# A change to a kernel

A Trainium2 kernel in raw Bass. Each change is traced through the code before it is run; then its result is given, and at the end why.

## The inputs

From the reference program:

~~~python
kernel_name = 'mk_flamingo_gated_d1_seqx_r4_e0b8fb'
~~~

The reference program's inputs, by name, type and shape:

~~~text
x: float32 [8, 512, 512]
ctx_2048: float32 [8, 1601, 512]
mask_BxS2_bk0: bool [8, 1601]
g_xattn: float32 [1]
g_ffn: float32 [1]
L0_ffn_w_gate: float32 [2048, 512]
L0_ffn_w_up: float32 [2048, 512]
L0_ffn_w_down: float32 [512, 2048]
~~~

## The kernel

This version passes the check below.

~~~python
from contextlib import ExitStack
import concourse.bass as bass
from concourse import mybir
F32 = mybir.dt.float32
F32R = mybir.dt.float32r
BF16 = mybir.dt.bfloat16
I32 = mybir.dt.int32
U8 = mybir.dt.uint8
ALU = mybir.AluOpType
ACT = mybir.ActivationFunctionType
AX = mybir.AxisListType
NB = 8
NT = 4
T = NB * NT
D = 512
DC = D // 128
M = 1601
NS = 13
HEAD = M - 12 * 128
I = 2048
EPS = 1e-5
SCALE = float(D) ** -0.5
NEG = 1e30
MAGIC = 12582912.0
GUESS = 1597463007.0
RING = 16
KR = 4
NW = 7
ROUND_POOL = (2, 3, 9, 10)
ABS_DVE = (2, 3, 7)
class Sem:
    def __init__(self, h):
        self.h, self.n = h, 0
class Queues:
    def __init__(self, names):
        self.q = {n: [] for n in names}
        self.open = {n: [] for n in names}
        self.live = {}
    def op(self, eng, fn, waits=(), inc=None, by=1):
        def run(e):
            for s, v in waits:
                if v > 0:
                    e.wait_ge(s.h, v)
            ins = fn(e)
            if inc is not None:
                ins.then_inc(inc.h, by)
        self.q[eng].append(run)
        if inc is not None:
            inc.n += by
    def plain(self, eng, fn):
        self.q[eng].append(fn)
    def begin(self, eng, j):
        def run(e):
            cm = e.If(self.live[eng] > j)
            cm.__enter__()
            self.open[eng].append(cm)
        self.q[eng].append(run)
    def other(self, eng, body):
        def close(e):
            self.open[eng].pop().__exit__(None, None, None)
            cm = e.Else()
            cm.__enter__()
            self.open[eng].append(cm)
        def end(e):
            self.open[eng].pop().__exit__(None, None, None)
        self.q[eng].append(close)
        body()
        self.q[eng].append(end)
def flamingo(nc, x, ctxt, mask, gx, gf, wg_d, wu_d, wd_d, ident_d, lower_d, slots_d, rows_d, out):
    ctx_rows = ctxt.rearrange("b m d -> (b m) d")
    x_t = x.rearrange("b (t p) d -> b p t d", p=128)
    out_t = out.rearrange("b (t p) d -> (b t) p d", p=128)
    with ExitStack() as ctx:
        def sb(name, shape, dt):
            return ctx.enter_context(nc.sbuf_tensor(name, shape, dt))
        def sem(name):
            return Sem(ctx.enter_context(nc.semaphore(name)))
        xr = sb("xr", [128, RING, D], F32)
        wg = sb("wg", [128, 16, DC, 128], BF16)
        wu = sb("wu", [128, 16, DC, 128], BF16)
        S = sb("S", [128, NS, 512], F32)
        kr = sb("kr", [128, KR, D], F32)
        xT = sb("xT", [128, 2, DC, 512], F32R)
        kh = sb("kh", [128, 2, D], F32R)
        kl = sb("kl", [128, 2, D], F32R)
        rowc = sb("rowc", [1, NB * NS], F32)
        wqn = sb("wqn", [128, 2, 2048], BF16)
        dg = sb("dg", [128, NT, 128], F32)
        xa = sb("xa", [128, D], F32)
        xn = sb("xn", [128, 2, D], F32)
        h = sb("h", [128, 2, 2048], F32)
        sg = sb("sg", [128, 2, 512], F32)
        xq = sb("xq", [128, D], BF16)
        xqT = sb("xqT", [128, 2, DC, 128], BF16)
        ident = sb("ident", [128, 128], F32)
        ones = sb("ones", [128, 128], F32)
        mk = sb("mk", [104, 128], U8)
        fl = sb("fl", [104, 1], F32)
        slotc = sb("slotc", [128, NS], F32)
        mT = sb("mT", [128, NB, NS], F32)
        pf = sb("pf", [128, 2, NB, NS], F32)
        bias = sb("bias", [128, NB * NS], F32)
        rI = sb("rI", [1, NB * NS], I32)
        nI = sb("nI", [1, NB], I32)
        vld = sb("vld", [128, NB], F32)
        g2 = sb("g2", [1, 2], F32)
        tg = sb("tg", [128, 2], F32)
        mrun = sb("mrun", [128, 512], F32)
        acc = sb("acc", [128, 512], F32)
        bmx = sb("bmx", [128, NT], F32)
        bst = sb("bst", [128, NT, 6], F32)
        mv = sb("mv", [128, 3, NT, 2], F32)
        nw = sb("nw", [128, 3, NT], F32)
        rst = sb("rst", [128, 3, NT], F32)
        nb = sb("nb", [128, 3, NT], F32)
        fo = sb("fo", [128, 2, NT], F32)
        wacc = sb("wacc", [128, 12], F32)
        wsum = sb("wsum", [128, 3], F32)
        wtot = sb("wtot", [128, 3], F32)
        ws = sb("ws", [128, 3], F32)
        winv = sb("winv", [128, 3], F32)
        am = sb("am", [128, T], F32)
        xs = sb("xs", [128, T], F32)
        xi = sb("xi", [128, T], F32)
        sg_ = sb("sg_", [128, T, 2], F32)
        hp = sb("hp", [128, T, 4], F32)
        hm = sb("hm", [128, T], F32)
        hs = sb("hs", [128, T], F32)
        hi = sb("hi", [128, T], F32)
        hf = sb("hf", [128, T], F32)
        magic = sb("magic", [128, 2], F32)
        tick = sb("tick", [128, 1], F32)
        P = ctx.enter_context(nc.psum_tensor("P", [128, 8, 512], F32))
        with ExitStack() as part:
            scr = part.enter_context(nc.sbuf_tensor("scr", [128, 2048], F32))
            stw = part.enter_context(nc.sbuf_tensor("stw", [128, 2, 2048], F32))
            junk = part.enter_context(nc.sbuf_tensor("junk", [128, 2048], BF16))
            stq = part.enter_context(nc.sbuf_tensor("stq", [128, 2048], F32))
        with ExitStack() as part:
            pp = part.enter_context(nc.sbuf_tensor("pp", [128, 4, 512], F32R))
            wd = part.enter_context(nc.sbuf_tensor("wd", [128, 16, D], BF16))
            hqT = part.enter_context(nc.sbuf_tensor("hqT", [128, 2, 16, 128], BF16))
            hq = part.enter_context(nc.sbuf_tensor("hq", [128, 2048], BF16))
        xTh, xTl = xT[:, 0], xT[:, 1]
        kTh = kh[:, :, :].rearrange("p r (c n) -> p r c n", c=DC)
        kTl = kl[:, :, :].rearrange("p r (c n) -> p r c n", c=DC)
        Sf = S[:, :, :].rearrange("p a b -> p (a b)")
        ph, pl = pp[:, 0:2], pp[:, 2:4]
        EM = scr[:, 0:(NB - 1) * NS * NS]
        pm, mS, rS = (scr[:, 1200 + 104 * u:1304 + 104 * u] for u in range(3))
        fb = Sf[0:104, 4608:4736]
        mkf = Sf[0:104, 4736:4864]
        lower = Sf[0:104, 4864:5072]
        O = [0, 2, 1, 3]
        ST, TB, SUM, DB = [5, 7], 6, 7, 6
        QT, KTB = [5, 7], [4, 3]
        c_in, c_mk0, c_mk, c_g = sem("c_in"), sem("c_mk0"), sem("c_mk"), sem("c_g")
        c_one = sem("c_one")
        c_v, c_pe = sem("c_v"), sem("c_pe")
        c_tab, c_row, c_tg = sem("c_tab"), sem("c_row"), sem("c_tg")
        s_x = [sem(f"s_x{b}") for b in range(NB)]
        s_wl = [sem(f"s_wl{c}") for c in range(NW)]
        s_ab, s_ad, s_ws, s_wa, s_wr, s_wp, s_wm, s_wq, s_vw = (
            sem(n) for n in ("s_ab", "s_ad", "s_ws", "s_wa", "s_wr", "s_wp", "s_wm", "s_wq", "s_vw"))
        s_wt = [[sem(f"s_wt{m}{r}") for r in range(2)] for m in range(3)]
        s_st_, s_pn, s_rs = sem("s_st_"), sem("s_pn"), sem("s_rs")
        s_xn = sem("s_xn")
        s_kt, s_h, s_l = sem("s_kt"), sem("s_h"), sem("s_l")
        s_k1 = [sem(f"s_k1_{j}") for j in range(NS)]
        s_k2 = [sem(f"s_k2_{j}") for j in range(NS)]
        s_qk, s_ss, s_tt, s_mx = (sem(n) for n in ("s_qk", "s_ss", "s_tt", "s_mx"))
        s_bx, s_dg, s_bm = sem("s_bx"), sem("s_dg"), sem("s_bm")
        s_kc, s_kn, s_sub, s_ex, s_pc, s_p, s_pv = (
            sem(n) for n in ("s_kc", "s_kn", "s_sub", "s_ex", "s_pc", "s_p", "s_pv"))
        s_fi, s_fin, s_tk = sem("s_fi"), sem("s_fin"), sem("s_tk")
        s_a0, s_ac, s_su, s_pt = sem("s_a0"), sem("s_ac"), sem("s_su"), sem("s_pt")
        b_v, b_xn, b_xi, b_xr, b_xq = (sem(n) for n in ("b_v", "b_xn", "b_xi", "b_xr", "b_xq"))
        b_xt = [sem(f"b_xt{i}") for i in range(2)]
        b_g, b_u, b_sg, b_hh, b_hp, b_hm, b_hr, b_hq = (
            sem(n) for n in ("b_g", "b_u", "b_sg", "b_hh", "b_hp", "b_hm", "b_hr", "b_hq"))
        b_ht = [sem(f"b_ht{i}") for i in range(2)]
        b_hz = sem("b_hz")
        b_d, b_y = sem("b_d"), sem("b_y")
        s_out = [sem(f"s_out{b}") for b in range(NB)]
        Q = Queues(["sp", "act", "dve", "pe", "pool"])
        op = Q.op
        def tile(i):
            return xr[:, i % RING, :]
        def load_x(b):
            waits = [(s_wq, 9)] if b == 2 else [(s_wq, 12)] if b == 3 else [(s_out[b - 4], 16 * NT)] if b >= 4 else []
            s = NT * b % RING
            op("sp", lambda e: e.dma_start(xr[:, s:s + NT, :], x_t[b]), waits=waits, inc=s_x[b], by=16)
        op("sp", lambda e: e.dma_start(ident[:, :], ident_d), inc=c_in, by=16)
        load_x(0)
        op("sp", lambda e: e.dma_start(lower[:, :], lower_d), inc=c_in, by=16)
        op("sp", lambda e: e.dma_start(slotc[:, :], slots_d), inc=c_in, by=16)
        op("sp", lambda e: e.dma_start(rowc[:, :], rows_d), inc=c_in, by=16)
        places = [stw[:, 0], xr[:, 8:12, :].rearrange("p t d -> p (t d)"), h[:, 1], stq[:, :],
                  xr[:, 12:16, :].rearrange("p t d -> p (t d)"), stw[:, 1], h[:, 0]]
        def stage(k):
            return places[k % NW]
        def load_chunk(k):
            m, c = divmod(k, 4)
            dst = stage(k)
            if m < 2:
                w = (wg_d, wu_d)[m][512 * c:512 * c + 512, :].rearrange("(t p) d -> p t d", p=128)
                dst = dst.rearrange("p (t d) -> p t d", t=4)
            else:
                w = wd_d[128 * c:128 * c + 128, :]
            op("sp", lambda e: e.dma_start(dst, w), waits=[(s_wq, k - NW + 1)], inc=s_wl[k % NW], by=16)
        for k in range(5):
            load_chunk(k)
        op("pool", lambda e: e.memset(mk[:, :], 0), inc=c_mk0)
        op("pool", lambda e: e.memset(ones[:, :], 1.0), inc=c_one)
        op("pool", lambda e: e.memset(magic[:, 0:1], MAGIC), inc=c_one)
        op("pool", lambda e: e.memset(magic[:, 1:2], -MAGIC), inc=c_one)
        op("act", lambda e: e.dma_start(mk[0:96, :],
                                        mask[:, HEAD:M].rearrange("b (c m) -> b c m", m=128)),
           waits=[(c_mk0, 1)], inc=c_mk, by=16)
        op("act", lambda e: e.dma_start(mk[96:104, 0:HEAD], mask[:, 0:HEAD]), inc=c_mk, by=16)
        op("act", lambda e: e.dma_start(g2[:, 0:1], gx.rearrange("(a n) -> a n", a=1)), inc=c_g, by=16)
        op("act", lambda e: e.dma_start(g2[:, 1:2], gf.rearrange("(a n) -> a n", a=1)), inc=c_g, by=16)
        def tables():
            def dv(fn, waits=()):
                op("dve", fn, waits=list(waits) + [(c_v, c_v.n)], inc=c_v)
            dv(lambda e: e.tensor_copy(mkf[:, :], mk[:, :]), [(c_mk, 32)])
            dv(lambda e: e.tensor_reduce(fl[:, :], mkf[:, :], AX.X, ALU.max))
            dv(lambda e: e.tensor_scalar(fb, ones[0:104, :], fl[:, 0:1], None, ALU.mult), [(c_one, 1)])
            op("pe", lambda e: e.transpose(P[:, 2, 0:104], mkf[:, :], ident[0:104, 0:104]),
               waits=[(c_v, 3), (c_in, 64)], inc=c_pe)
            op("pe", lambda e: e.matmul(P[:, 0, 0:208], fb, lower[:, :], start=True, stop=True), inc=c_pe)
            op("pe", lambda e: e.matmul(P[:, 1, 0:2], ones[0:1, :], g2[:, :], start=True, stop=True),
               waits=[(c_g, 32)], inc=c_pe)
            op("act", lambda e: e.activation(tg[:, :], P[:, 1, 0:2], ACT.Tanh), waits=[(c_pe, 3)], inc=c_tg)
            dv(lambda e: e.tensor_copy(mT[:, :, 0:12], P[:, 2, 0:96].rearrange("p (b c) -> p b c", b=NB)), [(c_pe, 1)])
            dv(lambda e: e.tensor_copy(mT[:, :, 12], P[:, 2, 96:104]))
            dv(lambda e: e.tensor_copy(pf[:, :, :, :], P[:, 0, 0:208].rearrange("p (a b c) -> p a b c", a=2, b=NB)),
               [(c_pe, 2)])
            dv(lambda e: e.tensor_scalar(vld[:, :], pf[:, 0, :, 12], 1.0, tg[:, 0:1], ALU.min, ALU.mult), [(c_tg, 1)])
            dv(lambda e: e.tensor_copy(nI[:, :], pf[0:1, 0, :, 12]))
            dv(lambda e: e.tensor_tensor(pf[:, 0], pf[:, 0], pf[:, 1], ALU.mult))
        def slots(p, lo, hi):
            n = hi - lo
            return (pf[0:p, 0, lo:hi].unsqueeze(2).broadcast_to([p, n, NS, NS]),
                    slotc[0:p, :].unsqueeze(1).unsqueeze(3).broadcast_to([p, n, NS, NS]),
                    EM[0:p, 0:n * NS * NS].rearrange("p (b j c) -> p b j c", b=n, j=NS))
        def rows(lo, hi, waits=()):
            def dv(fn, waits=()):
                op("dve", fn, waits=list(waits) + [(c_v, c_v.n)], inc=c_v)
            place, slot, same = slots(1, lo, hi)
            n, f = hi - lo, rS[0:1, 0:NS * (hi - lo)]
            first = rowc[0:1, NS * lo:NS * hi].rearrange("p (b c) -> p b c", b=n).unsqueeze(2)
            dv(lambda e: e.tensor_tensor(same, place, slot, ALU.is_equal), waits)
            dv(lambda e: e.tensor_tensor(same, same, first.broadcast_to([1, n, NS, NS]), ALU.mult))
            dv(lambda e: e.tensor_reduce(f, same.rearrange("p b j c -> p (b j) c"), AX.X, ALU.add))
            op("dve", lambda e: e.tensor_copy(rI[:, NS * lo:NS * hi], f), waits=[(c_v, c_v.n)], inc=c_row)
        def mask_bias(lo, hi, waits=()):
            def dv(fn, waits=()):
                op("dve", fn, waits=list(waits) + [(c_v, c_v.n)], inc=c_v)
            _, slot, same = slots(128, lo, hi)
            n, used, m = hi - lo, pm[:, 0:NS * (hi - lo)].rearrange("p (b c) -> p b c", b=hi - lo), mS[:, 0:NS * (hi - lo)]
            dv(lambda e: e.tensor_tensor(used, pf[:, 0, lo:hi], mT[:, lo:hi, :], ALU.mult), [(c_row, c_row.n), *waits])
            dv(lambda e: e.tensor_tensor(same, used.unsqueeze(2).broadcast_to([128, n, NS, NS]), slot, ALU.is_equal))
            dv(lambda e: e.tensor_reduce(m, same.rearrange("p b j c -> p (b j) c"), AX.X, ALU.add))
            op("dve", lambda e: e.tensor_scalar(bias[:, NS * lo:NS * hi], m, 1.0, NEG, ALU.subtract, ALU.mult),
               waits=[(c_v, c_v.n)], inc=c_tab)
        def load_live(eng, b):
            def run(e):
                e.wait_ge(c_row.h, 1)
                Q.live[eng] = e.value_load(nI[0:1, b:b + 1], min_val=0, max_val=NS)
            Q.plain(eng, run)
        def fill(eng, sems, count):
            def run(e):
                e.drain().then_inc(sems[0].h, count)
                for s in sems[1:]:
                    e.sem_inc(s.h, count)
            Q.plain(eng, run)
        def stats_tile(i, ready):
            op("dve", lambda e: e.bn_stats(bst[:, i % NT, :], tile(i)),
               waits=ready + ([(s_st_, s_st_.n)] if i % NT == 0 else []), inc=s_st_)
        def stats_merge(r, lo=0, hi=NT):
            for t in range(lo, hi):
                waits = [(s_st_, s_st_.n)] if t == lo else []
                op("dve", lambda e, t=t: e.bn_aggr(mv[:, r, t, :], bst[:, t, :]),
                   waits=waits + ([(s_rs, s_rs.n)] if t == 0 else []), inc=s_st_)
            return s_st_.n
        def stats_end(r, done, used, lo=0, hi=NT):
            def pn(fn, waits=None, inc=None):
                op("pool", fn, waits=[(s_pn, s_pn.n)] if waits is None else waits, inc=inc or s_pn)
            v, y, a = (nw[:, u, lo:hi] for u in range(3))
            pn(lambda e: e.tensor_scalar(v, mv[:, r, lo:hi, 1], EPS, None, ALU.add), [(s_st_, done), (s_rs, s_rs.n)] + used)
            pn(lambda e: e.tensor_scalar(y.bitcast(I32), v.bitcast(I32), -0.5, GUESS, ALU.mult, ALU.add))
            for it in range(3):
                pn(lambda e: e.tensor_tensor(a, y, y, ALU.mult))
                pn(lambda e: e.tensor_tensor(a, a, v, ALU.mult))
                pn(lambda e: e.tensor_scalar(a, a, -0.5, 1.5, ALU.mult, ALU.add))
                if it < 2:
                    pn(lambda e: e.tensor_tensor(y, y, a, ALU.mult))
                else:
                    pn(lambda e: e.tensor_tensor(rst[:, r, lo:hi], y, a, ALU.mult))
            pn(lambda e: e.tensor_tensor(a, rst[:, r, lo:hi], mv[:, r, lo:hi, 0], ALU.mult))
            pn(lambda e: e.tensor_scalar(nb[:, r, lo:hi], a, -1.0, None, ALU.mult), inc=s_rs)
            return s_rs.n
        ln1, ln2 = {}, {}
        merged = {}
        def stats1(b, t, end=True):
            stats_tile(NT * b + t, [(s_x[b], 16)])
            if t == NT - 1:
                merged[b] = stats_merge(0)
                if end:
                    stats1_end(b)
        def stats1_end(b):
            ln1[b] = stats_end(0, merged[b], [(s_xn, s_xn.n)])
        def stats2(b, t, parts=(NT,)):
            stats_tile(NT * b + t, [(s_fin, NT * b + t + 1)])
            if t + 1 in parts:
                r, lo = 1 + b % 2, max([p for p in parts if p <= t], default=0)
                n = stats_end(r, stats_merge(r, lo, t + 1), [(b_xn, NT * (b - 1))], lo, t + 1)
                ln2.update({(b, u): n for u in range(lo, t + 1)})
        def summed(k):
            return (s_ad, ABS_DVE.index(k) + 1) if k in ABS_DVE else (s_ab, k + 1 - sum(d < k for d in ABS_DVE))
        def weight_abs(k):
            ready = [(s_wl[k % NW], 16 * (k // NW + 1))]
            if k in ABS_DVE:
                op("dve", lambda e: e.tensor_reduce(wacc[:, k:k + 1], stage(k), AX.X, ALU.add,
                                                    apply_absolute_value=True), waits=ready, inc=s_ad)
            else:
                op("act", lambda e: e.activation(junk[:, :], stage(k), ACT.Abs, accum_out=wacc[:, k:k + 1]),
                   waits=ready + [(s_ab, s_ab.n)], inc=s_ab)
        def weight_scale(m):
            op("dve", lambda e: e.tensor_reduce(wsum[:, m:m + 1], wacc[:, 4 * m:4 * m + 4], AX.X, ALU.add),
               waits=[summed(4 * m + c) for c in range(4)], inc=s_ws)
            op("pool", lambda e: e.partition_all_reduce(wtot[:, m:m + 1], wsum[:, m:m + 1], 128,
                                                        bass.bass_isa.ReduceOp.add),
               waits=[(s_ws, m + 1)], inc=s_wa)
        def weight_steps(m):
            op("dve", lambda e: e.tensor_scalar(ws[:, m:m + 1], wtot[:, m:m + 1], 2.0 ** -20, EPS, ALU.mult, ALU.add),
               waits=[(s_wa, m + 1)], inc=s_vw)
            op("dve", lambda e: e.reciprocal(winv[:, m:m + 1], ws[:, m:m + 1]), waits=[(s_vw, s_vw.n)], inc=s_vw)
            if m == 2:
                op("dve", lambda e: e.tensor_scalar(ws[:, 2:3], ws[:, 2:3], tg[:, 1:2], None, ALU.mult),
                   waits=[(c_tg, 1), (s_vw, s_vw.n)], inc=s_vw)
        def turned(k):
            m, c = divmod(k, 4)
            return s_wt[m][c % 2], 16 * (c // 2 + 1)
        def all_turned(m):
            return [turned(4 * m + 2), turned(4 * m + 3)]
        def rounded(k):
            return (s_wp, ROUND_POOL.index(k) + 1) if k in ROUND_POOL else (s_wr, k + 1 - sum(d < k for d in ROUND_POOL))
        def weight_round(k):
            waits = [(s_vw, 2 * (k // 4) + 2), (c_one, 3), summed(k)]
            step = winv[:, k // 4:k // 4 + 1]
            if k in ROUND_POOL:
                op("pool", lambda e: e.tensor_scalar(stage(k), stage(k), step, MAGIC, ALU.mult, ALU.add), waits=waits, inc=s_wp)
            else:
                op("act", lambda e: e.activation(stage(k), stage(k), ACT.Identity, bias=magic[:, 0:1], scale=step),
                   waits=waits, inc=s_wr)
        def weight_quant(k):
            m, c = divmod(k, 4)
            w = wqn[:, k % 2, :]
            op("dve", lambda e: e.tensor_scalar(w, stage(k), MAGIC, -1.0, ALU.subtract, ALU.max),
               waits=[rounded(k)] + ([turned(k - 2)] if k >= 2 else []), inc=s_wm)
            op("dve", lambda e: e.tensor_scalar(w, w, 1.0, None, ALU.min), waits=[(s_wm, k + 1)], inc=s_wq)
            if m < 2:
                dst = (wg, wu)[m][:, 4 * c:4 * c + 4].rearrange("p t c i -> p (t c) i")
            else:
                dst = wd[:, :, 128 * c:128 * c + 128]
            op("sp", lambda e: e.dma_start_transpose(dst, w), waits=[(s_wq, k + 1)], inc=turned(k)[0], by=16)
            if k + NW < 10:
                load_chunk(k + NW)
        def turn_blocks(src, bank, waits):
            def tr(e):
                for c in range(DC):
                    ins = e.transpose(P[:, bank, 128 * c:128 * c + 128], src[:, 128 * c:128 * c + 128], ident[:, :])
                return ins
            op("pe", tr, waits=waits + [(c_in, 64)], inc=s_kt)
        def split_high(bank, dst_h, waits):
            ps = P[:, bank, :].rearrange("p (c n) -> p c n", c=DC)
            op("act", lambda e: e.activation(dst_h, ps, ACT.Copy), waits=[(s_kt, s_h.n + 1)] + waits, inc=s_h)
        def split_low(bank, dst_h, dst_l):
            ps = P[:, bank, :].rearrange("p (c n) -> p c n", c=DC)
            op("dve", lambda e: e.tensor_tensor(dst_l, ps, dst_h.bitcast(F32), ALU.subtract),
               waits=[(s_h, s_l.n + 1)], inc=s_l)
        def query_norm(b, t):
            op("act", lambda e: e.activation(xa[:, :], tile(NT * b + t), ACT.Identity, bias=nb[:, 0, t:t + 1],
                                             scale=rst[:, 0, t:t + 1]),
               waits=[(s_rs, ln1[b]), (s_kt, s_kt.n)], inc=s_xn)
        def query_turn(b, t, fi=0):
            turn_blocks(xa[:, :], QT[t % 2], [(s_xn, s_xn.n), (s_l, s_kt.n - 1 if t else s_kt.n), (s_ss, NS * b),
                                              (s_fi, fi)])
        def query_high(b, t):
            split_high(QT[t % 2], xTh[:, :, 128 * t:128 * t + 128], [(s_qk, NS * b)])
        def query_low(b, t):
            split_low(QT[t % 2], xTh[:, :, 128 * t:128 * t + 128], xTl[:, :, 128 * t:128 * t + 128])
        def fill_loads(sems, b, j, high):
            def run(e):
                for s in sems[j:high]:
                    if b:
                        e.wait_ge(s.h, 16 * b)
                    e.sem_inc(s.h, 16)
            Q.plain("sp", run)
        def load_rows(b, j, waits, s):
            def run(e):
                e.wait_ge(c_row.h, 2 if b else 1)
                for w, v in waits:
                    if v > 0:
                        e.wait_ge(w.h, v)
                row = e.value_load(rI[0:1, NS * b + j:NS * b + j + 1], min_val=0, max_val=NB * M - 128)
                e.dma_start(kr[:, j % KR, :], ctx_rows[bass.ds(row, 128), :]).then_inc(s.h, 16)
            Q.plain("sp", run)
        def loads(b, low, high, waits, sems):
            load_live("sp", b)
            def one(j):
                load_rows(b, j, waits(j), sems[j])
            def tail(eng, j):
                if j < high:
                    fill_loads(sems, b, j, high)
            if low == 0:
                one(0)
            nest(["sp"], one, tail, max(low, 1), high)
        def nest(engines, body, tail, low=1, high=NS):
            for j in range(low, high):
                for e_ in engines:
                    Q.begin(e_, j)
                body(j)
            for e_ in engines:
                tail(e_, high)
            for j in range(high - 1, low - 1, -1):
                for e_ in engines:
                    Q.other(e_, lambda: tail(e_, j))
        turned_before = [0]
        def scores(b):
            n0 = NS * b
            at = {}
            def room(j):
                return [(s_kt, at["k"] + j - KR + 1) if j >= KR else (s_kn, n0)]
            def turn(j):
                if j == 0:
                    at["k"] = s_kt.n
                waits = [(s_k1[j], 16 * (b + 1)), (s_l, at["k"] + j - 1 if j >= 2 else turned_before[0]), (b_y, NT * (b - 2))]
                if j == 1:
                    waits.append((b_hh, b_hh.n))
                turn_blocks(kr[:, j % KR, :], KTB[j % 2], waits)
            def parts(j):
                split_high(KTB[j % 2], kTh[:, j % 2], [(s_qk, n0 + j - 1) if j >= 2 else (s_pv, n0)])
                split_low(KTB[j % 2], kTh[:, j % 2], kTl[:, j % 2])
            def qk(j):
                base = at["k"]
                def run(e):
                    k = 0
                    for c in range(DC):
                        for kk, xx in ((kTh, xTh), (kTh, xTl), (kTl, xTh)):
                            ins = e.matmul(P[:, ST[j % 2], :], kk[:, j % 2, c, :], xx[:, c, :],
                                           start=(k == 0), stop=(k == 3 * DC - 1))
                            k += 1
                    return ins
                op("pe", run, waits=[(s_l, base + j + 1), (s_ss, n0 + max(j - 1, 0)), (s_fi, s_fi.n)], inc=s_qk)
            def store(j):
                op("act", lambda e: e.activation(S[:, j, :], P[:, ST[j % 2], :], ACT.Identity,
                                                 bias=bias[:, n0 + j:n0 + j + 1], scale=SCALE),
                   waits=[(s_qk, n0 + j + 1), (s_p, n0), (s_ac, n0), (c_tab, min(b + 1, 3))], inc=s_ss)
            def peak(j):
                if j == 0:
                    op("dve", lambda e: e.tensor_copy(mrun[:, :], S[:, 0, :]),
                       waits=[(s_ss, n0 + 1), (s_tt, b)], inc=s_mx)
                else:
                    op("dve", lambda e: e.tensor_tensor(mrun[:, :], mrun[:, :], S[:, j, :], ALU.max),
                       waits=[(s_ss, n0 + j + 1), (s_mx, n0 + j)], inc=s_mx)
            def tail(eng, j):
                if eng == "pe":
                    qk(j - 1)
                    sems = [s_kt, s_qk]
                elif eng == "act":
                    store(j - 1)
                    sems = [s_h, s_ss]
                elif eng == "dve":
                    peak(j - 1)
                    sems = [s_l, s_mx]
                if j < NS:
                    fill(eng, sems, NS - j)
            def body(j):
                turn(j)
                parts(j)
                qk(j - 1)
                store(j - 1)
                peak(j - 1)
            def others():
                loads(b, KR, NS, room, s_k1)
                engines = ("pe", "act", "dve")
                for e_ in engines:
                    load_live(e_, b)
                nest(engines, body, tail)
                s_kt.n = s_h.n = s_l.n = turned_before[0] = at["k"] + NS
                for s in (s_qk, s_ss, s_mx):
                    s.n = n0 + NS
            return lambda: loads(b, 0, KR, room, s_k1), lambda: turn(0), lambda: parts(0), others
        def peaks(b):
            def tr(e):
                for t in range(NT):
                    ins = e.transpose(P[:, TB, 128 * t:128 * t + 128], mrun[:, 128 * t:128 * t + 128], ident[:, :])
                return ins
            op("pe", tr, waits=[(s_mx, NS * (b + 1)), (s_sub, NS * b), (b_y, b_d.n)], inc=s_tt)
        def peaks_find(b):
            op("dve", lambda e: e.tensor_reduce(bmx[:, :], P[:, TB, :].rearrange("p (t m) -> p t m", t=NT),
                                                AX.X, ALU.max), waits=[(s_tt, b + 1), (s_dg, b)], inc=s_bx)
            op("pool", lambda e: e.tensor_tensor(dg[:, :, :], ident[:, :].unsqueeze(1).broadcast_to([128, NT, 128]),
                                                 bmx[:, :].unsqueeze(2).broadcast_to([128, NT, 128]), ALU.mult),
               waits=[(s_bx, b + 1), (s_bm, b), (c_in, 64)], inc=s_dg)
        def peaks_spread(b):
            op("pe", lambda e: e.matmul(P[:, TB, :], ones[:, :], dg[:, :, :].rearrange("p t n -> p (t n)"),
                                        start=True, stop=True),
               waits=[(s_dg, b + 1), (c_one, 1)], inc=s_bm)
        def values(b):
            n0 = NS * b
            seen = s_kt.n
            def room(j):
                return [(s_kn, n0 + j - KR + 1) if j >= KR else (s_kt, seen)]
            def keys(j):
                op("act", lambda e: e.activation(kh[:, j % 2, :], kr[:, j % KR, :], ACT.Copy),
                   waits=[(s_k2[j], 16 * (b + 1)), (s_pv, n0 + j - 1) if j >= 2 else (s_qk, n0 + NS)], inc=s_kc)
                op("pool", lambda e: e.tensor_tensor(kl[:, j % 2, :], kr[:, j % KR, :], kh[:, j % 2, :].bitcast(F32),
                                                     ALU.subtract),
                   waits=[(s_kc, n0 + j + 1)], inc=s_kn)
            def sub(j):
                op("dve", lambda e: e.tensor_tensor(S[:, j, :], S[:, j, :], P[:, TB, :], ALU.subtract),
                   waits=[(s_bm, b + 1), (s_ss, n0 + j + 1)], inc=s_sub)
            def exp(j):
                op("act", lambda e: e.activation(S[:, j, :], S[:, j, :], ACT.Exp),
                   waits=[(s_sub, n0 + j + 1)], inc=s_ex)
            def total(j):
                op("pool", lambda e: e.tensor_tensor(acc[:, :], acc[:, :], S[:, j, :], ALU.add),
                   waits=[(s_ex, n0 + j + 1), (s_ac, n0 + j), (s_a0, b + 1)], inc=s_ac)
            def parts(j):
                op("dve", lambda e: e.tensor_copy(ph[:, j % 2, :], S[:, j, :]),
                   waits=[(s_ex, n0 + j + 1), (s_pv, n0 + max(j - 1, 0)), (c_tab, min(b + 1, 3))], inc=s_pc)
                op("dve", lambda e: e.tensor_tensor(pl[:, j % 2, :], S[:, j, :], ph[:, j % 2, :].bitcast(F32),
                                                    ALU.subtract),
                   waits=[(s_pc, n0 + j + 1)], inc=s_p)
            def sums(j):
                def run(e):
                    for t in range(NT):
                        ins = e.matmul(P[:, SUM, 2 * t:2 * t + 2], acc[:, 128 * t:128 * t + 128], ones[:, 0:2],
                                       start=True, stop=True)
                    return ins
                op("pe", run, waits=[(s_ac, n0 + j + 1), (s_ss, n0 + NS), (c_one, 1)], inc=s_su)
            def pv(j, last=False):
                n = b_hh.n
                free = [(b_hh, n - 1), (b_hh, n - 1), (b_sg, n), (b_hh, n)] if n and j == 0 else [None] * NT
                for t in range(NT):
                    def run(e, t=t):
                        a, z = ph[:, j % 2, 128 * t:128 * t + 128], pl[:, j % 2, 128 * t:128 * t + 128]
                        for k, (w, v) in enumerate(((a, kh), (a, kl), (z, kh))):
                            ins = e.matmul(P[:, O[t], :], w, v[:, j % 2, :], start=(j == 0 and k == 0), stop=(k == 2),
                                           skip_group_check=True)
                        return ins
                    waits = [free[t]] if free[t] else []
                    if t == 0:
                        waits += [(s_p, n0 + j + 1), (s_kn, n0 + j + 1), (s_fin, NT * b), (s_ss, n0 + NS), (c_tg, 1), (s_l, s_l.n)]
                    if last and t == 2:
                        sums(j)
                    op("pe", run, waits=waits, inc=s_pt if last and t < NT - 1 else s_pv if t == NT - 1 else None)
            def tail(eng, j):
                sems = {"dve": [s_sub, s_pc, s_p], "act": [s_kc, s_ex], "pool": [s_kn, s_ac], "pe": [s_pv]}
                if eng == "pe":
                    pv(j - 1, True)
                if j < NS:
                    fill(eng, sems[eng], NS - j)
            def body(j):
                keys(j)
                sub(j)
                exp(j)
                total(j)
                parts(j)
                pv(j - 1)
            def others():
                loads(b, KR, NS, room, s_k2)
                engines = ("pool", "dve", "act", "pe")
                for e_ in engines:
                    load_live(e_, b)
                nest(engines, body, tail)
                for s in (s_sub, s_pc, s_p, s_ex, s_kc, s_kn, s_ac, s_pv):
                    s.n = n0 + NS
                s_su.n, s_pt.n = b + 1, (NT - 1) * (b + 1)
            def clear():
                op("pool", lambda e: e.memset(acc[:, :], 0.0), waits=[(s_su, b), (s_ac, n0)], inc=s_a0)
            def first():
                exp(0)
                total(0)
            return (lambda: loads(b, 0, KR, room, s_k2), lambda: (clear(), keys(0)), lambda: sub(0), first,
                    lambda: parts(0), others)
        def silu_table(b):
            op("act", lambda e: e.activation(tick[:, :], ones[:, 0:1], ACT.Silu), waits=[(s_tk, b)], inc=s_tk)
        def readout_scale(b):
            op("dve", lambda e: e.reciprocal(fo[:, 0, :], P[:, SUM, 0:2 * NT].rearrange("p (t a) -> p t a", a=2)[:, :, 0]),
               waits=[(s_su, b + 1), (s_fin, NT * b)], inc=s_fi)
            op("dve", lambda e: e.tensor_scalar(fo[:, 1, :], fo[:, 0, :], vld[:, b:b + 1], None, ALU.mult),
               waits=[(s_fi, s_fi.n)], inc=s_fi)
        def readout_tile(b, t):
            op("dve", lambda e: e.scalar_tensor_tensor(
                tile(NT * b + t), P[:, O[t], :], fo[:, 1, t:t + 1], tile(NT * b + t), ALU.mult, ALU.add),
               waits=[(s_fi, 2 * b + 2), (s_pv, NS * (b + 1)) if t == NT - 1 else (s_pt, (NT - 1) * b + t + 1)],
               inc=s_fin)
        def pre_norm(i):
            b, t = divmod(i, NT)
            r = 1 + b % 2
            op("act", lambda e: e.activation(xn[:, i % 2, :], tile(i), ACT.Identity, bias=nb[:, r, t:t + 1],
                                             scale=rst[:, r, t:t + 1]),
               waits=[(s_rs, ln2[b, t]), (b_xq, i - 1)], inc=b_xn)
        def pre_max(i):
            op("dve", lambda e: e.tensor_reduce(am[:, i:i + 1], xn[:, i % 2, :], AX.X, ALU.max,
                                                apply_absolute_value=True),
               waits=[(b_xn, i + 1)], inc=b_v)
            op("dve", lambda e: e.tensor_scalar(xs[:, i:i + 1], am[:, i:i + 1], 1.0 / 127.0, EPS, ALU.mult, ALU.add),
               waits=[(b_v, b_v.n)], inc=b_v)
            op("dve", lambda e: e.reciprocal(xi[:, i:i + 1], xs[:, i:i + 1]), waits=[(b_v, b_v.n)], inc=b_xi)
            op("dve", lambda e: e.tensor_scalar(sg_[:, i, :], ws[:, 0:2], xs[:, i:i + 1], None, ALU.mult),
               waits=[(s_vw, s_vw.n)], inc=b_xi)
        def pre_round(i):
            op("act", lambda e: e.activation(xn[:, i % 2, :], xn[:, i % 2, :], ACT.Identity, bias=magic[:, 0:1],
                                             scale=xi[:, i:i + 1]),
               waits=[(b_xi, 2 * i + 2), (c_one, 3)], inc=b_xr)
        def pre_cast(i):
            op("dve", lambda e: e.tensor_scalar(xq[:, :], xn[:, i % 2, :], MAGIC, None, ALU.subtract),
               waits=[(b_xr, i + 1)] + ([(b_xt[(i - 1) % 2], 16 * ((i - 1) // 2 + 1))] if i else []), inc=b_xq)
            op("sp", lambda e: e.dma_start_transpose(xqT[:, i % 2], xq[:, :]),
               waits=[(b_xq, i + 1), (b_u, 4 * (i - 1))], inc=b_xt[i % 2], by=16)
        def gate_up(i, q, fin=0, split=0):
            n = 4 * i + q
            for w, bank, s, m in ((wg, n % 2, b_g, 0), (wu, 2 + n % 2, b_u, 1)):
                def run(e, w=w, bank=bank):
                    for c in range(DC):
                        ins = e.matmul(P[:, bank, :], xqT[:, i % 2, c, :], w[:, 4 * q:4 * q + 4, c, :],
                                       start=(c == 0), stop=(c == DC - 1))
                    return ins
                waits = [(b_xt[i % 2], 16 * (i // 2 + 1)), (s_fin, fin and fin + 2 * q + m + 1), (s_l, split)] + (all_turned(m) if i else [turned(4 * m + q)])
                waits.append((b_sg, n - 1) if m == 0 else (b_hh, n - 1))
                op("pe", run, waits=waits, inc=s)
        def silu(i, q):
            n = 4 * i + q
            op("act", lambda e: e.activation(sg[:, n % 2, :], P[:, n % 2, :], ACT.Silu, scale=sg_[:, i, 0:1]),
               waits=[(b_g, n + 1), (b_hh, n - 1), (b_xi, 2 * i + 2)], inc=b_sg)
        def hidden(i, q):
            n = 4 * i + q
            op("dve", lambda e: e.scalar_tensor_tensor(h[:, i % 2, 512 * q:512 * q + 512], P[:, 2 + n % 2, :],
                                                       sg_[:, i, 1:2], sg[:, n % 2, :], ALU.mult, ALU.mult),
               waits=[(b_u, n + 1), (b_sg, n + 1), (b_hq, 2 * (i - 1)), (s_wq, 10 if i else 7)], inc=b_hh)
        def hid_max(i, q):
            op("dve", lambda e: e.tensor_reduce(hp[:, i, q:q + 1], h[:, i % 2, 512 * q:512 * q + 512], AX.X, ALU.max,
                                                apply_absolute_value=True),
               waits=[(b_hh, 4 * i + q + 1)], inc=b_hp)
        def hid_scale(i):
            op("dve", lambda e: e.tensor_reduce(hm[:, i:i + 1], hp[:, i, :], AX.X, ALU.max),
               waits=[(b_hp, 4 * i + 4)], inc=b_hm)
            op("dve", lambda e: e.tensor_scalar(hs[:, i:i + 1], hm[:, i:i + 1], 1.0 / 127.0, EPS, ALU.mult, ALU.add),
               waits=[(b_hm, b_hm.n)], inc=b_hm)
            op("dve", lambda e: e.reciprocal(hi[:, i:i + 1], hs[:, i:i + 1]), waits=[(b_hm, b_hm.n)], inc=b_hm)
            op("dve", lambda e: e.tensor_scalar(hf[:, i:i + 1], hs[:, i:i + 1], ws[:, 2:3], None, ALU.mult), inc=b_hm)
        def hid_round(i, a):
            v = h[:, i % 2, 1024 * a:1024 * a + 1024]
            op("act", lambda e: e.activation(v, v, ACT.Identity, bias=magic[:, 0:1], scale=hi[:, i:i + 1]),
               waits=[(b_hm, 4 * i + 4), (c_one, 3)], inc=b_hr)
        def hid_cast(i, a, eng="act"):
            dst, src = hq[:, 1024 * a:1024 * a + 1024], h[:, i % 2, 1024 * a:1024 * a + 1024]
            op(eng, (lambda e: e.activation(dst, src, ACT.Identity, bias=magic[:, 1:2])) if eng == "act" else
               (lambda e: e.tensor_scalar(dst, src, MAGIC, None, ALU.subtract)),
               waits=[(b_hr, 2 * i + a + 1), (s_wq, 11)] + ([(b_ht[(i - 1) % 2], 16 * ((i - 1) // 2 + 1))] if i else []), inc=b_hq)
            if a == 1 or i == T - 1:
                n = slice(8 * a if i == T - 1 else 0, 8 * a + 8)
                op("sp", lambda e: e.dma_start_transpose(hqT[:, i % 2, n], hq[:, 128 * n.start:128 * n.stop]),
                   waits=[(b_hq, 2 * i + a + 1), (b_d, i - 1), summed(11)], inc=b_hz if n.start else b_ht[i % 2], by=16)
        def bank(i):
            return KTB[0] if i % NT == NT - 1 and i // NT + 2 < NB else DB
        def down(i):
            def run(e):
                for c in range(16):
                    if c == 8 and i == T - 1:
                        e.wait_ge(b_hz.h, 16)
                    ins = e.matmul(P[:, bank(i), :], hqT[:, i % 2, c, :], wd[:, c, :], start=(c == 0), stop=(c == 15))
                return ins
            op("pe", run, waits=[(b_ht[i % 2], 16 * (i // 2 + 1)), (b_y, i if bank(i) == bank(i - 1) else i - 1), (s_l, s_l.n) if bank(i) == KTB[0] else (s_sub, s_sub.n)] + all_turned(2), inc=b_d)
        def finish(i):
            op("dve", lambda e: e.scalar_tensor_tensor(tile(i), P[:, bank(i), :], hf[:, i:i + 1], tile(i), ALU.mult, ALU.add),
               waits=[(b_d, i + 1)], inc=b_y)
            op("sp", lambda e: e.dma_start(out_t[i], tile(i)), waits=[(b_y, i + 1)], inc=s_out[i // NT], by=16)
        for t in range(NT):
            stats1(0, t)
        weight_abs(0)
        tables()
        rows(0, 1)
        weight_abs(1)
        weight_abs(2)
        query_norm(0, 0)
        query_turn(0, 0)
        query_norm(0, 1)
        query_turn(0, 1)
        query_high(0, 0)
        query_low(0, 0)
        query_norm(0, 2)
        query_turn(0, 2)
        query_high(0, 1)
        query_low(0, 1)
        weight_abs(3)
        weight_scale(0)
        query_norm(0, 3)
        query_turn(0, 3)
        query_high(0, 2)
        query_low(0, 2)
        k_load, k_turn, k_parts, k_others = scores(0)
        k_load()
        load_chunk(5)
        load_chunk(6)
        load_x(1)
        query_high(0, 3)
        query_low(0, 3)
        weight_steps(0)
        k_turn()
        k_parts()
        mask_bias(0, 1)
        for k in (2, 3):
            weight_round(k)
        for k in (0, 1):
            weight_round(k)
            weight_quant(k)
        weight_abs(4)
        k_others()
        v_load, v_keys, v_sub, v_exp, v_parts, v_others = values(0)
        v_load()
        peaks(0)
        weight_abs(5)
        peaks_find(0)
        peaks_spread(0)
        weight_abs(6)
        weight_abs(7)
        weight_scale(1)
        v_keys()
        v_sub()
        v_exp()
        v_parts()
        weight_steps(1)
        weight_round(4)
        weight_quant(2)
        v_others()
        silu_table(0)
        for k in (5, 6, 7):
            weight_round(k)
        weight_quant(3)
        load_chunk(10)
        readout_scale(0)
        for t in range(NT):
            readout_tile(0, t)
            if t == 0:
                stats2(0, 0, (1, NT))
        for t in range(1, NT):
            stats2(0, t, (1, NT))
        weight_abs(8)
        weight_quant(4)
        for t in range(NT):
            stats1(1, t)
        pre_norm(0)
        pre_max(0)
        pre_round(0)
        pre_cast(0)
        load_chunk(11)
        weight_abs(9)
        pre_norm(1)
        weight_quant(5)
        weight_quant(6)
        rows(1, NB, [(s_pv, NS)])
        weight_quant(7)
        query_norm(1, 0)
        weight_abs(10)
        k_load, k_turn, k_parts, k_others = scores(1)
        k_load()
        due = {}
        for i in range(T + 2):
            g, t = divmod(i, NT)
            b, c = g + 1, g + 2
            live = i < T
            att = live and b < NB
            more = live and c < NB
            fresh = att and t == 3
            for q in range(4):
                if live:
                    gate_up(i, q, NT * b if att and t == 2 and q < 2 else 0, s_l.n if att and (t, q) == (1, 1) else 0)
                if i == 0:
                    query_turn(1, q, 2)
                elif att and (t, q) == (0, 0):
                    k_turn()
                if att and (t, q) == (1, 0):
                    peaks(b)
                if att and (t, q) == (1, 2):
                    peaks_spread(b)
                if (i, q) == (2, 1):
                    query_turn(c, 0)
                if more and (t, q) in ((2, 3), (3, 1)):
                    query_turn(c, 1 + ((2, 3), (3, 1)).index((t, q)), 2 * c)
                if fresh and q == 2:
                    pre_round(i + 1)
                    pre_cast(i + 1)
                if live:
                    silu(i, q)
                if (i, q) == (2, 0):
                    query_norm(c, 0)
                if i == 0:
                    query_high(1, q)
                    if q < 3:
                        query_norm(1, q + 1)
                    if q == 1:
                        weight_abs(11)
                if fresh and q == 1:
                    pre_norm(i + 1)
                if (i, q) == (3, 0):
                    mask_bias(2, NB, [(s_pv, 2 * NS)])
                if i + 1 < T and not fresh and q == 1:
                    pre_round(i + 1)
                if more and (t, q) in ((2, 1), (3, 0), (3, 2)):
                    u = ((2, 1), (3, 0), (3, 2)).index((t, q))
                    query_high(c, u)
                    query_norm(c, u + 1)
                if (i, q) == (1, 0):
                    weight_round(11)
                if att and (t, q) == (1, 3):
                    v_exp()
                    hid_round(i - 1, 1)
                    v_parts()
                elif 1 <= i <= T and not (att and t == 1 and q):
                    if g == NB - 1:
                        if q < 2:
                            hid_round(i - 1, q)
                    elif i < T:
                        (hid_round if q < 2 else hid_cast)(i - 1, q % 2)
                    elif q % 2:
                        hid_round(i - 1, q // 2)
                        hid_cast(i - 1, q // 2, "dve")
                if live:
                    hidden(i, q)
                if i == 0:
                    query_low(1, q)
                if g == NB - 1 and q in (1, 2):
                    hid_cast(i - 1, q - 1, "dve")
                if (i, q) == (0, 2):
                    weight_scale(2)
                if (i, q) == (0, 3):
                    weight_steps(2)
                if (i, q) == (2, 0):
                    weight_quant(11)
                    load_x(3)
                if att and (t, q) == (1, 0):
                    peaks_find(b)
                    hid_max(i - 1, 3)
                    hid_scale(i - 1)
                if att and (t, q) == (1, 2):
                    v_keys()
                    v_sub()
                if live and q and not (att and (t, q) == (1, 3)):
                    hid_max(i, q - 1)
                if att and g and (t, q) == (1, 2):
                    hid_cast(i - 1, 0, "dve")
                if i + 1 < T and q == fresh:
                    pre_max(i + 1)
                if i + 1 < T and not fresh and q == 1:
                    pre_cast(i + 1)
                for tile_done in due.pop((i, q), []):
                    finish(tile_done)
                if att:
                    if i and (t, q) == (0, 1):
                        k_parts()
                    if more and t == (0 if g else 1):
                        for u in range(2 * q - 4, 2 * q - 2) if q > 1 else []:
                            stats1(c, u, g > 0)
                    if t == 2:
                        stats2(b, q)
                    if more and (t, q) in ((2, 1), (3, 0), (3, 2)):
                        query_low(c, ((2, 1), (3, 0), (3, 2)).index((t, q)))
            if i == 0:
                k_turn()
                k_parts()
                mask_bias(1, 2)
                for k in (8, 9, 10):
                    weight_round(k)
                weight_quant(8)
                load_x(2)
                weight_quant(9)
            if i >= 2:
                down(i - 2)
                when = (i, 4) if att and t == 0 or i == T + 1 else (i + 1, 4) if att and t == 1 else \
                    (i + 1, 0) if att and t == 2 else (i + 1, 1)
                due.setdefault(when, []).append(i - 2)
            if more and t == 3:
                query_turn(c, 3, 2 * c)
            for tile_done in due.pop((i, 4), []) if t == 0 else []:
                finish(tile_done)
            if att and t == 0:
                k_others()
                v_load, v_keys, v_sub, v_exp, v_parts, v_others = values(b)
                v_load()
            if att and t == 1:
                if g:
                    hid_cast(i - 1, 1, "dve")
                v_others()
                if not g:
                    stats1_end(c)
                elif more:
                    query_norm(c, 0)
                    query_turn(c, 0)
                silu_table(b)
                if not g:
                    weight_quant(10)
                readout_scale(b)
                for u in range(NT):
                    readout_tile(b, u)
                if not g:
                    hid_cast(0, 0, "dve")
                    hid_cast(0, 1, "dve")
            if live:
                if att and t == 1:
                    hid_max(i, 2)
                if not (att and t == 0):
                    hid_max(i, 3)
                    hid_scale(i)
                if i + 2 < T and not (att and t == 2):
                    pre_norm(i + 2)
            for tile_done in due.pop((i, 4), []):
                finish(tile_done)
            if more and t == 3:
                query_high(c, 3)
                query_low(c, 3)
            if t == 3 and g >= 1 and g + 3 < NB:
                load_x(g + 3)
            if more and t == 2:
                k_load, k_turn, k_parts, k_others = scores(c)
                k_load()
        def end(e):
            for s in s_out:
                e.wait_ge(s.h, 16 * NT)
        Q.plain("sp", end)
        block = ctx.enter_context(nc.Block())
        def play(name):
            def run(e):
                for f in Q.q[name]:
                    f(e)
            return run
        block.sync(play("sp"))
        block.gpsimd(play("pool"))
        block.scalar(play("act"))
        block.vector(play("dve"))
        block.tensor(play("pe"))
def kernel(x, ctx_2048, mask_BxS2_bk0, g_xattn, g_ffn, L0_ffn_w_gate, L0_ffn_w_up, L0_ffn_w_down):
    import numpy as np
    import concourse.bacc as bacc
    from concourse.bass_utils import run_bass_kernel_spmd
    nc = bacc.Bacc("TRN2", target_bir_lowering=False, num_devices=1)
    where = [(12 * b + c if c < 12 else 96 + b) for b in range(NB) for c in range(NS)]
    lower = np.zeros((104, 2, NB, NS), np.float32)
    for b in range(NB):
        for c in range(NS):
            lower[where[NS * b + c], 1, b, c] = 1
            lower[where[NS * b + c], 0, b, c:] = 1
    starts = [b * M + (HEAD + 128 * c if c < 12 else 0) for b in range(NB) for c in range(NS)]
    arrays = {
        "in_x": x, "in_ctx": ctx_2048, "in_mask": mask_BxS2_bk0,
        "in_gx": g_xattn, "in_gf": g_ffn, "in_wg": L0_ffn_w_gate, "in_wu": L0_ffn_w_up, "in_wd": L0_ffn_w_down,
        "in_ident": np.eye(128, dtype=np.float32),
        "in_lower": lower.reshape(104, 208),
        "in_slots": np.tile(np.arange(1, NS + 1, dtype=np.float32), (128, 1)),
        "in_rows": np.array([starts], np.float32),
    }
    arrays = {k: np.ascontiguousarray(a) for k, a in arrays.items()}
    args = [nc.dram_tensor(k, a.shape, mybir.dt.from_np(a.dtype), kind="ExternalInput").ap() for k, a in arrays.items()]
    out = nc.dram_tensor("out_0", (NB, 512, D), F32, kind="ExternalOutput").ap()
    flamingo(nc, *args, out)
    return run_bass_kernel_spmd(nc, [arrays], core_ids=[0]).results[0]["out_0"]
~~~

## The check

Each version is built for the chip and then run in the instruction-level simulator with its race detector on. The run must end, and the outputs must be finite and agree with the reference within bounds. A version can fail by a data race, a semaphore race, a deadlock, NaN or inf, wrong values, a read of memory that it has not written, or a refusal by the build. The simulator fills memory that was never written with NaN and refuses most reads of bytes that still belong to an earlier tile.

## Change 1, to the kernel above

~~~diff
--- before.py
+++ after.py
@@ -27,6 +27,7 @@
 KR = 4
 NW = 7
 ROUND_POOL = (2, 3, 9, 10)
+QUANT_POOL = (2, 3)
 ABS_DVE = (2, 3, 7)
 class Sem:
     def __init__(self, h):
@@ -358,9 +359,12 @@
         def weight_quant(k):
             m, c = divmod(k, 4)
             w = wqn[:, k % 2, :]
-            op("dve", lambda e: e.tensor_scalar(w, stage(k), MAGIC, -1.0, ALU.subtract, ALU.max),
-               waits=[rounded(k)] + ([turned(k - 2)] if k >= 2 else []), inc=s_wm)
-            op("dve", lambda e: e.tensor_scalar(w, w, 1.0, None, ALU.min), waits=[(s_wm, k + 1)], inc=s_wq)
+            eng = "pool" if k in QUANT_POOL else "dve"
+            waits = [rounded(k)] + ([turned(k - 2)] if k >= 2 else [])
+            if k == QUANT_POOL[-1] + 1:
+                waits.append((s_wq, k))
+            op(eng, lambda e: e.tensor_scalar(w, stage(k), MAGIC, -1.0, ALU.subtract, ALU.max), waits=waits, inc=s_wm)
+            op(eng, lambda e: e.tensor_scalar(w, w, 1.0, None, ALU.min), waits=[(s_wm, k + 1)], inc=s_wq)
             if m < 2:
                 dst = (wg, wu)[m][:, 4 * c:4 * c + 4].rearrange("p t c i -> p (t c) i")
             else:
@@ -669,6 +673,8 @@
                 op("sp", lambda e: e.dma_start_transpose(hqT[:, i % 2, n], hq[:, 128 * n.start:128 * n.stop]),
                    waits=[(b_hq, 2 * i + a + 1), (b_d, i - 1), summed(11)], inc=b_hz if n.start else b_ht[i % 2], by=16)
         def bank(i):
+            if i >= T - 6:
+                return KTB[0] if i % 2 else DB
             return KTB[0] if i % NT == NT - 1 and i // NT + 2 < NB else DB
         def down(i):
             def run(e):
@@ -721,6 +727,8 @@
         for k in (0, 1):
             weight_round(k)
             weight_quant(k)
+        for k in (2, 3):
+            weight_quant(k)
         weight_abs(4)
         k_others()
         v_load, v_keys, v_sub, v_exp, v_parts, v_others = values(0)
@@ -738,12 +746,10 @@
         v_parts()
         weight_steps(1)
         weight_round(4)
-        weight_quant(2)
         v_others()
         silu_table(0)
         for k in (5, 6, 7):
             weight_round(k)
-        weight_quant(3)
         load_chunk(10)
         readout_scale(0)
         for t in range(NT):
~~~

### Trace

1. Hunks in order.
 - `QUANT_POOL = (2, 3)` is added.
 - `weight_quant`: both ops of k = 2, 3 go to the pool queue, touching `wqn`, `stage(k)`, `s_wm`, `s_wq`. At k = 4 a wait `(s_wq, 4)` is added.
 - `bank(i)`: for i >= 26, odd i takes `KTB[0]` = PSUM bank 4 and even i takes bank 6.
 - `weight_quant(2)` and `(3)` are now emitted right after `(0, 1)`, before `weight_abs(4)` and `k_others()`. The SP transposes and `load_chunk(9)` move with them.
 - The two later calls, after `weight_round(4)` and before `load_chunk(10)`, are removed.

2. Operand legality. The pool ops are `tensor_scalar` on SBUF: fp32 `stage(k)` to bf16 `wqn`, then bf16 in place. GpSimd reads and writes SBUF, and no PSUM is involved. `weight_round` already issues `tensor_scalar` on pool. `stage(2)` is `h[:, 1]` and `stage(3)` is `stq`. Both are written by `load_chunk` and rounded by pool under `s_wp`, and `rounded(2)` = `(s_wp, 1)`, `rounded(3)` = `(s_wp, 2)`. The writers precede the first reads.

3. Buffer reuse in `wqn`. k = 2 writes `wqn[:, 0]` after `turned(0)` = `(s_wt[0][0], 16)`, so the transpose of chunk 0 has read it. k = 3 writes `wqn[:, 1]` after `turned(1)`, and k = 4 writes slot 0 after `turned(2)` = `(s_wt[0][0], 32)`. As long as each transpose really began after its own quantisation, the slots are safe. That condition rests on `s_wq`, examined in step 8.

4. Does SP deadlock? SP now has transpose 0 (`s_wq` 1), `load_chunk(7)` (`s_wq` 1), transpose 1 and `load_chunk(8)` (2), transpose 2 and `load_chunk(9)` (3), transpose 3 (4), then the later key rows. Pool k = 2 needs round 2, hence `s_vw` 2 and `summed(2)`, and transpose 0, which is earlier on SP. Pool k = 3 needs transpose 1, also earlier. None needs a key row j >= 4, whose loads come after on SP. The first four rows come from `k_load`, before all of this. No cycle.

5. Does earlier `load_chunk(9)` overwrite anything? It fills `stage(9)` = places[2] = `h[:, 1]` after `(s_wq, 3)`. `load_chunk(10)` fills `stq` after `(s_wq, 4)`. If the count meant all of chunks 0..k-7, the source reads would be over. `hidden` for i = 1 waits `(s_wq, 10)`, which is past the use of chunk 9. The chunk loads keep their order in `s_wl`.

6. Down banks. i = 25 and 26 both use bank 6, so `down(26)` waits `(b_y, 26)`. `down(27)` uses bank 4 and waits `(b_y, 26)`; the last earlier down in bank 4 is i = 23, whose finish is done by then, and `(s_l, s_l.n)` closes the last key split of scores(7), which reads bank 4. `down(28)` in bank 6 waits `(b_y, 27)`, so `finish(26)` is over. `down(31)` in bank 4 waits `(b_y, 30)`, covering `finish(29)`. Bank 6's other readers (`peaks_find(7)` and `sub` of values(7)) are covered by the `s_sub` wait of `down(26)`, and `peaks(7)` is emitted at i = 25, before `down(26)`. `finish(i)` reads the same `bank(i)` function. Each `finish` is emitted without needing a later `down`. This hunk holds.

7. Shared counters on two engines. `s_wm` and `s_wq` were raised only by DVE; now the raises are:
 - `s_wm`: DVE k = 0, DVE k = 1, pool k = 2, pool k = 3, then DVE.
 - The waits are `(s_wm, k + 1)`: DVE second op of k = 1 waits for 2, pool second op of k = 2 waits for 3.
 Question: can pool's k = 2 first op raise `s_wm` before DVE's k = 1 first op does? Pool waits only `rounded(2)` = `(s_wp, 1)` and `turned(0)`. `turned(0)` is the completion of a DMA waiting `(s_wq, 1)`, which follows DVE k = 0 only. Earlier pool work is the memsets, `stats_end`, the weight-sum reduction and rounds 2 and 3; none follows DVE k = 1. DVE k = 1 first op waits `rounded(1)` = `(s_wr, 2)` from ScalarE's round of chunk 1, and nothing on pool's path waits for `s_wr` 2.
 So with `s_wm` at 1 after k = 0, the step to 2 can come from pool or from DVE. The wait `(s_wm, 2)` of DVE's second op can be met by pool's increment while DVE's own first write into `wqn[:, 1]` is not complete. The Trainium skill's VectorE page states that DRAIN does not make a same-engine read-after-write safe, so this wait was needed.

8. The same test for `s_wq`. Pool's k = 2 second op waits `(s_wm, 3)`, which needs k = 0, 1 and 2 first ops complete. It does not need DVE's k = 1 second op. So `s_wq` can go from 1 to 2 by pool. SP's transpose of chunk 1 waits `(s_wq, 2)` and can then read `wqn[:, 1]` before the `min` with 1.0 is written. `load_chunk(8)` waits `(s_wq, 2)` as well, though its source was already consumed at first-op time.

9. Does the added guard close it? It is appended only when `k == QUANT_POOL[-1] + 1`, that is k = 4: the hand-back from pool to DVE. There, `(s_wq, 4)` needs all four second ops, so k = 4 is ordered. The hand-over at k = 2 has no matching `(s_wq, 2)`. For k = 3 pool waits `turned(1)`, whose DMA itself waits on the ambiguous count of 2. Typical timing (a DMA receipt of about 2 µs after `s_wq` 1) may place DVE first, but that is timing and not an order.

10. Weighing. Banks and SP order hold. The unguarded hand-over from DVE to pool leaves waits for `s_wm` 2 and `s_wq` 2 that increments from two unordered engines can satisfy. The missing order exists on every schedule, and it is met near the start, at chunk 1. The possible data overlap in `wqn[:, 1]` is its consequence. The forecast is that the race detector reports a semaphore race.

Verdict before the run: it fails with a semaphore race (chance of passing: 6 in 100).

### Result

The version failed with a semaphore race.

~~~text
SemaphoreRace: Pool (I-6399) increments semaphore 131:s_wm from 2 to 3 and is not ordered after DVE (I-12789)'s wait for it >= 2, which can be met by DVE (I-12787) (incremented it to 2) and also by this update: on hardware the wait may pass after either.
~~~

## Trying a fix

Steps 7 to 9 found it: DVE I-12789 is chunk 1's `min`, waiting `s_wm` >= 2; I-12787 is its first op; Pool I-6399 is chunk 2's first op, raising 2 to 3. The hand-over at k = 2 needs the wait `(s_wq, 2)`.

~~~diff
--- before.py
+++ after.py
@@ -362,5 +362,5 @@
             eng = "pool" if k in QUANT_POOL else "dve"
             waits = [rounded(k)] + ([turned(k - 2)] if k >= 2 else [])
-            if k == QUANT_POOL[-1] + 1:
+            if k in (QUANT_POOL[0], QUANT_POOL[-1] + 1):
                 waits.append((s_wq, k))
             op(eng, lambda e: e.tensor_scalar(w, stage(k), MAGIC, -1.0, ALU.subtract, ALU.max), waits=waits, inc=s_wm)
~~~

Pool's k = 2 now starts after DVE's chunk 1 `min`, so its raises of `s_wm` and `s_wq` follow the increments of chunks 0 and 1 that the waits in question count; k = 4 was already guarded. DVE k = 1 needs only ScalarE's round and transpose-free inputs, so no cycle arises. The remaining risk is a second fault in the moved transposes or the bank change; both look ordered. Chance of passing: 88 in 100.

The patched version passed the check.

The pass confirms that the wait `(s_wq, 2)` on Pool's k = 2 orders the hand-over; the patched version was not run on a chip. The patch cures the fault. It gives up any overlap of Pool's first op on chunk 2 with DVE's two ops on chunk 1. The counters stay shared, and the new `bank(i)` ran only with the rest, so no run tested it alone.

## Why change 1 failed

For a wait for at least a count, an increment that the wait did not count but that could also meet it in place of a counted one must be ordered after the wait or after the increments that it counted. Pool's raise of `s_wm` for chunk 2 was ordered after neither. Before the change, DVE's single queue raised both `s_wm` and `s_wq`, which kept their increments in chunk order.

A chip could be harmed: `min` could read `wqn[:, 1]` early, since the VectorE page says DRAIN does not protect a same-engine read-after-write, or the transpose could read it before `min`. Such harm was not run.

The trace in hindsight. Steps 7 and 9 decided it, and both hold. The result settles the doubt about `s_wm`. The second ambiguity, on `s_wq` 2 in step 8, is not named by the message; it follows from the printed waits, and the patched version removes it through the same wait on Pool's k = 2. The patched version keeps the new `bank(i)`, and its pass is consistent with step 6 finding no fault there.

To carry over. When some iterations of a loop move to another engine but keep raising the same counting semaphores, check both hand-overs, into the new engine and back. A guard on one says nothing about the other.
